# A change to a kernel

A Trainium2 kernel in Tile. Each change is traced through the code before it is run; then its result is given, and at the end why.

## The kernel

This version passes the check below. Parts that the changes do not touch are left out, as marked.

~~~python
from contextlib import ExitStack
import concourse.bass as bass
import concourse.tile as tile
from concourse import mybir
from concourse.bass import ds, ts
from concourse.masks import make_causal_mask, make_identity
from concourse._compat import with_exitstack
F32 = mybir.dt.float32
I32 = mybir.dt.int32
AF = mybir.ActivationFunctionType
ALU = mybir.AluOpType
AX = mybir.AxisListType
ET = mybir.EngineType
PSUM = bass.MemoryType.PSUM
DRAM = bass.MemoryType.DRAM
P = 128
NEG = -1.0e30
BIG = 3.4e38
EPS = 1e-05
HD = 16
TOP_K = 6
NOWHERE = 1 << 20
GROUPS = (2, 4, 2)
SWAP = [(i + HD) % 32 for i in range(32)]
# ... lines 25 to 40 left out
):
    nc = tc.nc
    B, S, D = x.shape
    NT = S // P
    ND = D // P
    E = gate_w.shape[1]
    EH = w1.shape[1] // (E + 2)
    HC = EH // 2
    HR = E * EH
    HS = 2 * EH
    WE = 2 * 2 * EH + 2 * D
    NH = (HR + HS + P - 1) // P
    NHS = NH - HR // P
    assert D == 2 * P and S == 512 and HR % P == 0 and sum(GROUPS) == B
    def rows(j):
        return min(P, HS - j * P)
    const = ctx.enter_context(tc.tile_pool(name="const", bufs=1))
    one = ctx.enter_context(tc.tile_pool(name="one", bufs=1))
    two = ctx.enter_context(tc.tile_pool(name="two", bufs=2))
    three = ctx.enter_context(tc.tile_pool(name="three", bufs=3))
    four = ctx.enter_context(tc.tile_pool(name="four", bufs=4))
    eight = ctx.enter_context(tc.tile_pool(name="eight", bufs=8))
    ten = ctx.enter_context(tc.tile_pool(name="ten", bufs=8))
    many = ctx.enter_context(tc.tile_pool(name="many", bufs=14))
    dram = ctx.enter_context(tc.tile_pool(name="dram", bufs=1, space=DRAM))
    ps_o = ctx.enter_context(tc.tile_pool(name="ps_o", bufs=1, space=PSUM))
    ps = ctx.enter_context(tc.tile_pool(name="ps", bufs=7, space=PSUM))
    xts = {}
    def load_x(b):
        t = two.tile([P, NT, E + D], F32, tag="x", name=f"x_{b}")
        nc.sync.dma_start(out=t[:, :, E:], in_=x[b].rearrange("(t p) d -> p t d", p=P))
        xts[b] = t
    load_x(0)
    wqkv_sb = const.tile([P, ND, 3 * D], F32, name="wqkv_sb")
    nc.scalar.dma_start(out=wqkv_sb, in_=w_qkv.rearrange("(c p) n -> p c n", p=P))
    wout_sb = const.tile([P, ND, D], F32, name="wout_sb")
    nc.sync.dma_start(out=wout_sb, in_=w_out.rearrange("(c p) n -> p c n", p=P))
    gw_sb = const.tile([P, ND, E], F32, name="gw_sb")
    nc.sync.dma_start(out=gw_sb, in_=gate_w.rearrange("(c p) n -> p c n", p=P))
    gb_sb = const.tile([P, E], F32, name="gb_sb")
    nc.sync.dma_start(out=gb_sb, in_=gate_b.partition_broadcast(P))
    b1_sb = const.tile([P, NH], F32, name="b1_sb")
    nc.sync.dma_start(out=b1_sb, in_=b1)
    b3_sb = const.tile([P, NH], F32, name="b3_sb")
    nc.sync.dma_start(out=b3_sb, in_=b3)
    ws13_sb = const.tile([P, ND, 2 * HS], F32, name="ws13_sb")
    for i, w in enumerate((w1, w3)):
        nc.sync.dma_start(
            out=ws13_sb[:, :, ts(i, HS)], in_=w[:, HR:].rearrange("(c p) n -> p c n", p=P)
        )
    ws2_sb = const.tile([P, NHS, D], F32, name="ws2_sb")
# ... lines 92 to 94 left out
    LAST = rows(NHS - 1)
# ... lines 96 to 98 left out
    we_sb = const.tile([P, E * WE], F32, name="we_sb")
    wev = we_sb.rearrange("p (e n) -> p e n", e=E)
    for c in range(ND):
        for i, w in enumerate((w1, w3)):
            nc.sync.dma_start(
                out=wev[:, :, (2 * c + i) * EH : (2 * c + i + 1) * EH],
                in_=w[ts(c, P), :HR].rearrange("p (e n) -> p e n", e=E),
            )
    for c in range(2):
        nc.sync.dma_start(
            out=wev[:HC, :, 4 * EH + c * D : 4 * EH + (c + 1) * D],
            in_=w2[:HR, :].rearrange("(e c p) d -> c p e d", c=2, p=HC)[c],
        )
    nc.sync.dma_start(
        out=wev[HC : HC + 1, :, 4 * EH + D :], in_=b2[:E, :].unsqueeze(0)
    )
    ident = const.tile([P, P], F32, name="ident")
    make_identity(nc, ident)
    none = const.tile([P, E + S], F32, name="none")
    mask = none[:, E:]
    nc.gpsimd.memset(mask[:, : S - P], 0.0)
    nc.vector.memset(none[:, :E].bitcast(I32), NOWHERE)
    make_causal_mask(nc, mask[:, S - P :], NEG)
    par = const.tile([P, 2], F32, name="par")
    nc.vector.tensor_reduce(
        par, ident.rearrange("p (g s i) -> p s g i", s=2, i=HD), AX.XY, ALU.add
    )
    lower = const.tile([P, E, E], F32, name="lower")
    nc.gpsimd.memset(lower, 1.0)
    nc.gpsimd.affine_select(
        out=lower,
        in_=lower,
        pattern=[[1, E], [-1, E]],
        compare_op=ALU.is_gt,
        fill=0.0,
        base=0,
        channel_multiplier=0,
    )
    ones = const.tile([P, P], F32, name="ones")
    nc.gpsimd.memset(ones, 1.0)
    before = const.tile([P, P], F32, name="before")
    nc.gpsimd.affine_select(
        out=before,
        in_=ones,
        pattern=[[1, P]],
        compare_op=ALU.is_gt,
        fill=0.0,
        base=0,
        channel_multiplier=-1,
    )
    kio = const.tile([P, TOP_K], F32, name="kio")
    nc.gpsimd.iota(
        kio, [[1, TOP_K]], base=0, channel_multiplier=0, allow_small_or_imprecise_dtypes=True
    )
    eio = const.tile([P, E], F32, name="eio")
# ... lines 154 to 156 left out
    pio = const.tile([P, 1], F32, name="pio")
# ... lines 158 to 160 left out
    pio6 = const.tile([P, 1], F32, name="pio6")
    nc.gpsimd.iota(
        pio6, [[0, 1]], base=0, channel_multiplier=TOP_K, allow_small_or_imprecise_dtypes=True
    )
    tio = const.tile([P, NT * max(GROUPS)], F32, name="tio")
    nc.gpsimd.iota(
        tio,
        [[P, NT * max(GROUPS)]],
        base=0,
        channel_multiplier=0,
        allow_small_or_imprecise_dtypes=True,
    )
    nhalf = const.tile([P, 1], F32, name="nhalf")
    nc.gpsimd.memset(nhalf, -0.5)
    hbs1 = const.tile([P, NHS], F32, name="hbs1")
    nc.vector.tensor_scalar_mul(hbs1, b1_sb[:, HR // P :], 0.5)
    bs3_sb = b3_sb[:, HR // P :]
    v2 = const.tile([P, NT, 8, 3, HD], F32, name="v2")
    nc.gpsimd.memset(v2, 1.0)
    hTs = []
    for i in range(2):
        t = const.tile([P, 2, P], F32, tag=f"hT{i}", name=f"hT{i}")
        nc.gpsimd.memset(t, 1.0)
        hTs.append(t)
    sh_last = const.tile([P, S], F32, name="sh_last")
    nc.gpsimd.memset(sh_last, 1.0)
    flats = dram.tile([2, HR], F32, tag="flats", name="flats")
    shift = dram.tile([E, 2 * EH], F32, tag="shift", name="shift")
    def shifts():
        for i, b_sb in enumerate((b1_sb, b3_sb)):
            pt = ps.tile([HR // P, P], F32, tag="ps", name=f"bt_{i}")
            nc.tensor.transpose(pt, b_sb[:, : HR // P], ident)
            bt = two.tile([HR // P, P], F32, tag="xgT", name=f"bts_{i}")
            nc.vector.tensor_copy(bt, pt)
            nc.sync.dma_start(out=flats[i].rearrange("(j p) -> j p", p=P), in_=bt)
        later(6, load_shifts)
    def load_shifts():
        lack = ten.tile([E, 2, EH], F32, tag="eT", name="lack")
        nc.sync.dma_start(out=lack, in_=flats.rearrange("i (e n) -> e i n", e=E))
        haves = []
        for c in range(ND):
            have = four.tile([E, 2, EH], F32, tag="yg", name=f"have_{c}")
            for i, w in enumerate((w1, w3)):
                nc.sync.dma_start(
                    out=have[:, i, :],
                    in_=w[(c + 1) * P - 1, :HR].rearrange("(e n) -> e n", e=E),
                )
            haves.append(have)
        def end_shifts():
            for have in haves:
                nc.vector.tensor_sub(lack, lack, have)
            nc.vector.tensor_scalar_mul(lack, lack, 0.5)
            nc.sync.dma_start(out=shift, in_=lack.rearrange("e i n -> e (i n)"))
        later(6, end_shifts)
    def shift_weights(e):
        c = four.tile([P, 2 * EH], F32, tag="yg", name=f"shift_{e}")
        nc.sync.dma_start(out=c, in_=shift[e].partition_broadcast(P))
        w = wev[:, e, : 4 * EH].rearrange("p (c n) -> p c n", c=ND)
        c = c.unsqueeze(1).to_broadcast([P, ND, 2 * EH])
        later(2, lambda: nc.vector.tensor_add(w, w, c))
    def moments(xt, nm):
        st = four.tile([P, nc.vector.BN_STATS_DIM], F32, tag="st", name=f"st_{nm}")
        nc.vector.bn_stats(st, xt)
        mv = four.tile([P, nc.vector.BN_AGGR_DIM], F32, tag="mv", name=f"mv_{nm}")
        nc.vector.bn_aggr(mv, st)
        rstd = four.tile([P, 1], F32, tag="rstd", name=f"rstd_{nm}")
        nc.vector.tensor_scalar_add(mv[:, 1:2], mv[:, 1:2], EPS)
        with tc.high_priority(offset=300):
            nc.gpsimd.tensor_tensor(rstd, mv[:, 1:2], nhalf, ALU.pow)
        return mv, rstd
    def scale(xt, mv, rstd):
        nc.vector.tensor_scalar(xt, xt, mv[:, 0:1], rstd, ALU.subtract, ALU.mult)
    class Group:
        pass
    groups, group_of = [], {}
    for g, n in enumerate(GROUPS):
# ... lines 237 to 240 left out
        o.tiles = n * S * TOP_K // P + E - 1
        assert o.tiles <= P
        o.xs = dram.tile([(E * o.cap) + E * P, E + D], F32, tag=f"xs{g}", name=f"xs_{g}")
        o.ys = dram.tile([n * S * TOP_K, D], F32, tag=f"ys{g}", name=f"ys_{g}")
        o.acc = dram.tile([n * S, D], F32, tag=f"acc{g}", name=f"acc_{g}")
# ... lines 246 to 251 left out
    po_bank = ps_o.tile([P, ND, 2, P], F32, tag="po", name="po")
    clock = {"now": 0}
    due = {}
    def later(n, fn, last=False):
        due.setdefault(clock["now"] + n, ([], []))[last or n > 2].append(fn)
    vals = []
    for i in range(2):
        t = const.tile([P, 3, E], F32, tag=f"vals{i}", name=f"vals{i}")
        nc.gpsimd.tensor_copy(t[:, 1, :], eio)
        vals.append(t)
    def attention(b):
        grp = group_of[b]
        st = {}
        def transpose_x():
            xT = st["xT"] = one.tile([P, ND, S], F32, tag="xT", name=f"xT_{b}")
            for c in range(ND):
                tp = ps.tile([P, S], F32, tag="ps", name=f"xp_{b}_{c}")
                for t in range(NT):
                    nc.tensor.transpose(tp[:, ts(t, P)], xts[b][:, t, E + c * P : E + (c + 1) * P], ident)
                nc.scalar.copy(xT[:, c, :], tp)
        def project_qk(m):
            xT = st["xT"]
            if m == 0:
                st["qT"] = one.tile([P, ND, 2, S], F32, tag="qT", name=f"qT_{b}")
                st["kT"] = one.tile([P, ND, S], F32, tag="kT", name=f"kT_{b}")
            qT, kT = st["qT"], st["kT"]
            for w in range(2):
                pr = ps.tile([P, S], F32, tag="ps", name=f"qk_{b}_{m}_{w}")
                for c in range(ND):
                    nc.tensor.matmul(
                        pr,
                        lhsT=wqkv_sb[:, c, w * D + m * P : w * D + (m + 1) * P],
                        rhs=xT[:, c, :],
                        start=(c == 0),
                        stop=(c == ND - 1),
                    )
                if w == 0:
                    for i in range(2):
                        nc.scalar.mul(qT[:, m, i, :], pr, par[:, i : i + 1])
                else:
                    nc.scalar.copy(kT[:, m, :], pr)
        def project_v():
            xT = st["xT"]
            for t in range(NT):
                pv = ps.tile([P, D], F32, tag="ps", name=f"v_{b}_{t}")
                for c in range(ND):
                    nc.tensor.matmul(
                        pv,
                        lhsT=xT[:, c, ts(t, P)],
                        rhs=wqkv_sb[:, c, 2 * D : 3 * D],
                        start=(c == 0),
                        stop=(c == ND - 1),
                    )
                (nc.scalar.copy if t % 2 else nc.vector.tensor_copy)(
                    v2[:, t, :, ::2, :], pv.rearrange("p (g s i) -> p g s i", s=2, i=HD)
                )
        def scores(q, m, s):
            n = (q + 1) * P
            qT, kT = st["qT"], st["kT"]
            es = []
            nb = four.tile([P, 4], F32, tag="nb", name=f"nb_{b}_{q}_{m}_{s}")
            scs = []
            for r in range(4):
                sc = ps.tile([P, S], F32, tag="ps", name=f"sc_{b}_{q}_{m}_{s}_{r}")
                nc.tensor.matmul(
                    sc[:, :n],
                    lhsT=qT[ts(r, 32), m, s, ts(q, P)],
                    rhs=kT[ts(r, 32), m, :n],
                    start=True,
                    stop=True,
                )
                scs.append(sc)
            for r in range(4):
                e = eight.tile([P, S], F32, tag="e", name=f"e_{b}_{q}_{m}_{s}_{r}")
                nc.vector.tensor_tensor_reduce(
                    out=e[:, :n],
                    in0=scs[r][:, :n],
                    in1=mask[:, S - n :],
                    scale=-0.25,
                    scalar=BIG,
                    op0=ALU.add,
                    op1=ALU.min,
                    accum_out=nb[:, r : r + 1],
                )
                nc.gpsimd.tensor_scalar(
                    e[:, :n], e[:, :n], -1.0, nb[:, r : r + 1], ALU.mult, ALU.add
                )
                es.append(e)
            return es
        def turn_weights(q, m, s, es):
            eTs = []
            for k in range(q + 1):
                tp = ps.tile([P, S], F32, tag="ps", name=f"tp_{b}_{q}_{m}_{s}_{k}")
                for r in range(4):
                    nc.tensor.transpose(tp[:, ts(r, P)], es[r][:, ts(k, P)], ident)
                eT = ten.tile([P, S], F32, tag="eT", name=f"eT_{b}_{q}_{m}_{s}_{k}")
                nc.scalar.activation(eT, tp, AF.Exp)
                eTs.append(eT)
            return eTs
        def weighted_v(q, m, s, eTs, po):
            for k in range(q + 1):
                for r in range(4):
                    nc.tensor.matmul(
                        po[ts(r, 32), s, :],
                        lhsT=v2[:, k, 4 * m + r, s : s + 2, :].rearrange("p h i -> p (h i)"),
                        rhs=eTs[k][:, ts(r, P)],
                        start=(k == 0),
                        stop=(k == q),
                    )
        def normalize(q, m, po, aT):
            nm = f"{b}_{q}_{m}"
            t = []
            for i in range(2):
                a = two.tile([P, P], F32, tag=f"t{i}", name=f"t{i}_{nm}")
                nc.scalar.mul(a, po[:, i, :], par[:, 1:2])
                t.append(a)
            later(1, lambda: divide(nm, m, po, t, aT))
        def divide(nm, m, po, t, aT):
            den = one.tile([P, P], F32, tag="den", name=f"den_{nm}")
            nc.vector.scalar_tensor_tensor(
                t[0], po[:, 1, :], par[:, 0:1], t[0], ALU.mult, ALU.add
            )
            nc.vector.stream_shuffle(den, t[0], SWAP)
            nc.vector.reciprocal(den, den)
            nc.vector.scalar_tensor_tensor(
                t[1], po[:, 0, :], par[:, 0:1], t[1], ALU.mult, ALU.add
            )
            nc.vector.tensor_mul(aT[:, m, :], t[1], den)
        def finish_tokens(t, aT):
            pr = ps.tile([P, D], F32, tag="ps", name=f"pr_{b}_{t}")
            for c in range(ND):
                nc.tensor.matmul(
                    pr,
                    lhsT=aT[:, c, :],
                    rhs=wout_sb[:, c, :],
                    start=(c == 0),
                    stop=(c == ND - 1),
                )
            xt = xts[b]
            nc.vector.tensor_add(xt[:, t, E:], pr, xt[:, t, E:])
            mv, rstd = moments(xt[:, t, E:], f"a_{b}_{t}")
            later(1, lambda: scale(xt[:, t, E:], mv, rstd))
        def transpose_tokens(t):
            tp = ps.tile([P, ND, P], F32, tag="ps", name=f"x1p_{b}_{t}")
            for c in range(ND):
                nc.tensor.transpose(tp[:, c, :], xts[b][:, t, E + c * P : E + (c + 1) * P], ident)
            if t == 0:
                x1Ts[b] = one.tile([P, ND, S], F32, tag="x1T", name=f"x1T_{b}")
            nc.scalar.copy(x1Ts[b][:, :, ts(t, P)], tp)
        def gate(t):
            pl = ps.tile([P, E], F32, tag="ps", name=f"pl_{b}_{t}")
            for c in range(ND):
                nc.tensor.matmul(
                    pl,
                    lhsT=x1Ts[b][:, c, ts(t, P)],
# ... lines 407 to 411 left out
            nmx = two.tile([P, 1], F32, tag="nmx", name=f"nmx_{nm}")
            nc.vector.tensor_reduce(nmx, pl, AX.X, ALU.max, negate=True)
            later(1, lambda: exps(t, pl, nmx))
        def exps(t, pl, nmx):
            nm = f"{b}_{t}"
            ex = two.tile([P, E], F32, tag="ex", name=f"ex_{nm}")
            sm = two.tile([P, 1], F32, tag="sm", name=f"sm_{nm}")
            nc.scalar.activation(ex, pl, AF.Exp, bias=nmx[:, 0:1], accum_out=sm[:, 0:1])
            later(0, lambda: compare(t, ex, sm), last=True)
        def compare(t, ex, sm):
# ... lines 422 to 427 left out
            bi = two.tile(shp, F32, tag="bi", name=f"bi_{nm}")
# ... lines 429 to 432 left out
            gt = one.tile(shp2, F32, tag="ohc", name=f"gt_{nm}")
            eq = one.tile(shp2, F32, tag="eq", name=f"eq_{nm}")
# ... lines 435 to 440 left out
        def choose(t, gt):
            nm = f"{b}_{t}"
            shp = [P, E]
            rank = two.tile(shp, F32, tag="rank", name=f"rank_{nm}")
            nc.vector.tensor_reduce(rank, gt, AX.X, ALU.add)
            sel = two.tile(shp, F32, tag="sel", name=f"sel_{nm}")
            nc.vector.tensor_scalar(sel, rank, TOP_K - 0.5, None, ALU.is_lt)
            st["gate", t] = rank, sel
        def place(t):
# ... lines 450 to 452 left out
            cnt = ps.tile([P, 2, E], F32, tag="ps", name=f"cnt_{nm}")
            for i, w in enumerate((before, ones)):
                nc.tensor.matmul(cnt[:, i, :], lhsT=w, rhs=sel, start=True, stop=True)
            run = four.tile([P, E], F32, tag="run", name=f"run_{nm}")
# ... lines 457 to 467 left out
            oh = two.tile([P, TOP_K, E], F32, tag="oh", name=f"oh_{nm}")
# ... lines 469 to 475 left out
            all3 = one.tile(shp3, F32, tag="all3", name=f"all3_{nm}")
# ... lines 477 to 481 left out
        def keep(t, all3):
            nm = f"{b}_{t}"
            kp = two.tile([P, 3, TOP_K], F32, tag="kp", name=f"kp_{nm}")
            nc.vector.tensor_reduce(kp.rearrange("p i k -> p k i"), all3, AX.X, ALU.add)
            if t == 0:
                kept[b] = eight.tile([P, NT, TOP_K], F32, tag="kept", name=f"kept_{b}")
            nc.vector.tensor_copy(kept[b][:, t], kp[:, 2])
            idi = two.tile([P, TOP_K], I32, tag="idi", name=f"idi_{nm}")
            nc.vector.scalar_tensor_tensor(
                idi, kp[:, 1], float(grp.cap), kp[:, 0], ALU.mult, ALU.add
            )
            st["idi", t] = idi
        def send(t, k0):
            idi = st["idi", t]
            for k in (k0, k0 + 1):
                d = nc.gpsimd.indirect_dma_start(
                    out=grp.xs,
                    out_offset=bass.IndirectOffsetOnAxis(ap=idi[:, k : k + 1], axis=0),
# ... lines 500 to 506 left out
                tc.add_to_no_dep_group(key, d.ins)
        steps = [(q, m, s) for q in range(NT) for m in range(ND) for s in range(2)]
        done = {}
        def front(i):
            if i < len(steps):
                done[i] = scores(*steps[i])
        def back(i):
            add_up(i)
            if 1 <= i <= len(steps):
                done[i - 1] = turn_weights(*steps[i - 1], done[i - 1])
        def add_up(i):
            if not 0 <= i - 2 < len(steps):
                return
            q, m, s = steps[i - 2]
            if s == 0:
                done["po"] = po_bank[:, m]
            if (m, s) == (0, 0):
                done["aT"] = two.tile([P, ND, P], F32, tag="aT", name=f"aT_{b}_{q}")
            weighted_v(q, m, s, done.pop(i - 2), done["po"])
            if s == 1:
                normalize(q, m, done["po"], done["aT"])
            if (m, s) == (ND - 1, 1):
                aT = done["aT"]
                later(3, lambda: finish_tokens(q, aT))
                later(5, lambda: transpose_tokens(q))
                later(6, lambda: gate(q))
                later(10, lambda: place(q))
                for i in range(3):
                    later(13 + i, lambda i=i: send(q, 2 * i))
        first = [transpose_x, lambda: project_qk(0), lambda: project_qk(1), project_v]
        units = [
            (lambda i=i: front(i), lambda i=i: back(i)) for i in range(len(steps) + 2)
        ]
        return first, units
    def shared_units(b):
        grp = group_of[b]
        hs = {}
        def hidden(j):
            n, x1T = rows(j), x1Ts[b]
            pa = ps.tile([P, S], F32, tag="ps", name=f"pa_{b}_{j}")
            pb = ps.tile([P, S], F32, tag="ps", name=f"pb_{b}_{j}")
            for i, acc in enumerate((pa, pb)):
                for c in range(ND):
                    nc.tensor.matmul(
                        acc[:n, :],
                        lhsT=ws13_sb[:, c, i * HS + j * P : i * HS + j * P + n],
                        rhs=x1T[:, c, :],
                        start=(c == 0),
                        stop=(c == ND - 1),
                    )
            ha = ten.tile([P, S], F32, tag="eT", name=f"sha_{b}_{j}")
            nc.scalar.activation(
                ha[:n, :], pa[:n, :], AF.Identity, bias=hbs1[:n, j : j + 1], scale=0.5
            )
            h = sh_last
            if j < NHS - 1:
                h = two.tile([P, S], F32, tag="sh", name=f"sh_{b}_{j}")
            nc.scalar.activation(h[:n, :], ha[:n, :], AF.Tanh)
            hb = ten.tile([P, S], F32, tag="eT", name=f"shb_{b}_{j}")
            nc.vector.scalar_tensor_tensor(
                hb[:n, :], pb[:n, :], bs3_sb[:n, j : j + 1], ha[:n, :], ALU.add, ALU.mult
            )
            hs[j] = h
            later(
                1,
                lambda: nc.vector.scalar_tensor_tensor(
                    h[:n, :], h[:n, :], 1.0, hb[:n, :], ALU.add, ALU.mult
                ),
            )
        def collect(t):
            py = ps.tile([P, D], F32, tag="ps", name=f"spy_{b}_{t}")
            for j in range(NHS):
                n = rows(j) + (j == NHS - 1)
                nc.tensor.matmul(
                    py,
                    lhsT=hs[j][:n, ts(t, P)],
                    rhs=ws2_sb[:n, j, :],
                    start=(j == 0),
                    stop=(j == NHS - 1),
                )
            z = xts[b][:, t, E:]
            nc.vector.tensor_add(z, py, z)
            at = (b - grp.batches[0]) * S + t * P
            nc.sync.dma_start(out=grp.acc[at : at + P, :], in_=z)
        units = [lambda j=j: hidden(j) for j in range(NHS)]
        units += [lambda t=t: collect(t) for t in range(NT)]
        return units
    why = "clamped on the chip, and a count of what it counts"
    def table(grp):
        g = grp.g
        nx = NT * len(grp.batches)
        shp = [P, E, nx]
        cmp = two.tile(shp, F32, tag="xgT", name=f"cmp_{g}")
# ... lines 600 to 605 left out
        n = two.tile([P, E], F32, tag="ntile", name=f"ntile_{g}")
        nc.vector.tensor_reduce(n, cmp, AX.X, ALU.add)
        lo = two.tile([P, E, E], F32, tag="xgT", name=f"lo_{g}")
        nc.vector.tensor_mul(lo, lower, n.unsqueeze(1).to_broadcast([P, E, E]))
        first = four.tile([P, E], F32, tag="first", name=f"first_{g}")
        grp.first = first
        nc.vector.tensor_reduce(first, lo, AX.X, ALU.add)
        past = two.tile([P, E], F32, tag="past", name=f"past_{g}")
        nc.vector.tensor_add(past, first, n)
        nc.vector.tensor_scalar(past, past, pio[:, 0:1], None, ALU.is_le)
        er = two.tile([P, 2], F32, tag="er", name=f"er_{g}")
        nc.vector.tensor_reduce(er[:, 0:1], past, AX.X, ALU.add)
        nc.vector.tensor_mul(past, past, n)
        i0 = two.tile([P, 1], F32, tag="i0", name=f"i0_{g}")
# ... lines 620 to 629 left out
        grp.er = er
        ends = two.tile([1, E], I32, tag="ends", name=f"ends_{g}")
# ... lines 632 to 655 left out
    def spread(grp):
        g = grp.g
        rows_ps = []
        for i in range(2):
            pt = ps.tile([1, P], F32, tag="ps", name=f"pt_{g}_{i}")
            nc.tensor.transpose(pt, grp.er[:, i : i + 1], ident)
            ti = two.tile([1, P], I32, tag=f"ti{i}", name=f"ti_{g}_{i}")
            nc.vector.tensor_copy(ti, pt)
            rows_ps.append(ti)
        grp.te, grp.tr = rows_ps
    def expert_units(grp):
        g = grp.g
        st = {}
        def fetch(j):
            if j >= grp.tiles:
                return
            if j % 4 == 0:
                n = min(4, grp.tiles - j)
                _, st["e"] = nc.values_load_multi_w_load_instructions(
                    grp.te[0:1, j : j + n],
                    engines=[ET.PE, ET.SP],
                    min_val=0,
                    max_val=E - 1,
                    skip_runtime_bounds_check_because=why,
                )
                _, st["r"] = nc.values_load_multi_w_load_instructions(
                    grp.tr[0:1, j : j + n],
                    engines=[ET.SP],
                    min_val=0,
                    max_val=E * grp.cap + (E - 1) * P,
                    skip_runtime_bounds_check_because=why,
                )
            e, r = st["e"][j % 4], st["r"][j % 4]
            pool, tag = (eight, "e") if g == len(groups) - 1 else (three, "xg")
            xg = pool.tile([P, D], F32, tag=tag, name=f"xg_{g}_{j}")
            nc.sync.dma_start(out=xg, in_=grp.xs[ds(r, P), E:])
            at = many.tile([P, 1], F32, tag="yat", name=f"yat_{g}_{j}")
            nc.sync.dma_start(out=at, in_=grp.xs[ds(r, P), ds(e, 1)])
            st["xg", j] = xg, e
            st["at", j] = at
        def turn(j):
            if j - 2 >= grp.tiles:
                return
            tp = ps.tile([P, 4, P], F32, tag="ps", name=f"tb_{g}_{j}")
            if 0 <= j - 2 < grp.tiles:
                h, e = st["h", j - 2]
                for c in range(2):
                    nc.tensor.transpose(tp[:HC, 2 + c, :], h[:, ts(c, HC)], ident)
            if j + 1 < grp.tiles:
                xg = st["xg", j + 1][0]
                for c in range(ND):
                    nc.tensor.transpose(tp[:, c, :], xg[:, ts(c, P)], ident)
            if 0 <= j - 2 < grp.tiles:
                hT = hTs[j % 2]
                nc.scalar.copy(hT[:HC], tp[:HC, 2:, :])
                st["hT", j - 2] = hT
            if j + 1 < grp.tiles:
                xgT = two.tile([P, ND, P], F32, tag="xgT", name=f"xgT_{g}_{j}")
# ... lines 714 to 717 left out
        def up(j):
            e = st["xg", j][1]
            xgT = st["xgT", j]
            pab = ps.tile([P, 2 * EH], F32, tag="ps", name=f"pab_{g}_{j}")
            for c in range(ND):
                nc.tensor.matmul(
                    pab,
                    lhsT=xgT[:, c, :],
                    rhs=we_sb[:, ds(e * WE + c * 2 * EH, 2 * EH)],
                    start=(c == 0),
                    stop=(c == ND - 1),
                )
            h = three.tile([P, EH], F32, tag="h", name=f"h_{g}_{j}")
            nc.scalar.activation(h, pab[:, :EH], AF.Tanh, scale=0.5)
            nc.vector.scalar_tensor_tensor(h, h, 1.0, pab[:, :EH], ALU.add, ALU.mult)
            nc.vector.scalar_tensor_tensor(h, h, 0.5, pab[:, EH:], ALU.mult, ALU.mult)
            st["h", j] = h, e
        def down(j):
            if j < 0:
                return
            hT, e = st["hT", j], st["h", j][1]
            py = ps.tile([P, D], F32, tag="ps", name=f"py_{g}_{j}")
            for c in range(2):
                nc.tensor.matmul(
                    py,
                    lhsT=hT[: HC + c, c, :],
                    rhs=we_sb[: HC + c, ds(e * WE + 4 * EH + c * D, D)],
                    start=(c == 0),
                    stop=(c == 1),
                )
            y = three.tile([P, D], F32, tag="y", name=f"y_{g}_{j}")
            nc.scalar.copy(y, py)
            d = nc.gpsimd.indirect_dma_start(
                out=grp.ys,
                out_offset=bass.IndirectOffsetOnAxis(ap=st["at", j].bitcast(I32), axis=0),
                in_=y,
                in_offset=None,
                bounds_check=len(grp.batches) * S * TOP_K - 1,
                oob_is_err=False,
            )
            key = f"rows_{g}"
            tc.declare_no_dep(d.ins, group=key, reason="a token's six rows are different rows")
            tc.add_to_no_dep_group(key, d.ins)
        ahead = 6 if g == len(groups) - 1 else 3
        def start():
            for j in range(ahead):
                fetch(j)
            turn(-1)
        units = [start]
        for j in range(grp.tiles + 3):
            def unit(j=j):
                fetch(j + ahead)
                turn(j)
                if j < grp.tiles:
                    up(j)
                down(j - 3)
            units.append(unit)
        return units
    def combine_units(grp):
        tiles = [(b, t) for b in grp.batches for t in range(NT)]
        st = {}
        def load(i):
            if i >= len(tiles):
                return
            b, t = tiles[i]
            at = (b - grp.batches[0]) * S + t * P
            pool, tag = (four, "yg") if grp.g else (three, "o")
            o = pool.tile([P, D], F32, tag=tag, name=f"o_{b}_{t}")
            nc.sync.dma_start(out=o, in_=grp.acc[at : at + P, :])
            yk = []
            for k in range(0, TOP_K, 2):
                pool, tag = (ten, "eT") if grp.g else (four, "yg")
                if grp is groups[-1] and i % 2:
                    pool, tag = eight, "e"
                y2 = pool.tile([P, 2, D], F32, tag=tag, name=f"yg_{b}_{t}_{k}")
                nc.sync.dma_start(
                    out=y2,
                    in_=grp.ys[at * TOP_K : (at + P) * TOP_K, :].rearrange(
                        "(p k) d -> p k d", k=TOP_K
                    )[:, k : k + 2, :],
                )
                yk += [y2[:, 0, :], y2[:, 1, :]]
            st[i] = o, yk
        def total(i):
            b, t = tiles[i]
            o, yk = st.pop(i)
            for k, y in enumerate(yk):
                nc.vector.scalar_tensor_tensor(
                    o, y, kept[b][:, t, k : k + 1], o, ALU.mult, ALU.add
                )
            st["last", i] = o, *moments(o, f"f_{b}_{t}")
        def leave(i):
            if i < 0:
                return
            b, t = tiles[i]
            o, mv, rstd = st.pop(("last", i))
            scale(o, mv, rstd)
            nc.sync.dma_start(out=out[b, ts(t, P), :], in_=o)
        ahead = 2 if grp is groups[-1] else 1
        units = [lambda: [load(i) for i in range(ahead)]]
        for i in range(len(tiles)):
            units.append(lambda i=i: (load(i + ahead), total(i), leave(i - 1)))
        units.append(lambda: leave(len(tiles) - 1))
        return units
    parts = [attention(b) for b in range(B)]
    line, sent = [], {}
    def nothing():
        pass
    def add(fn, behind=nothing):
        line.append((fn, behind))
    for fn in parts[0][0]:
        add(fn)
    rest = []
    for b in range(B):
        own = parts[b][1]
        for i, (fn, behind) in enumerate(own[:-2]):
            if i >= 7 and rest:
                add(lambda fn=fn, also=rest.pop(0): (fn(), also()), behind)
            else:
                add(fn, behind)
        nxt = parts[b + 1][0] if b + 1 < B else [nothing] * 4
        add(lambda a=own[-2][0], c=nxt[0]: (a(), c()), own[-2][1])
        add(lambda a=own[-1][0], c=nxt[1]: (a(), c()), own[-1][1])
        sent[b] = len(line) - 1 + 15
        add(nxt[2])
# ... lines 843 to 846 left out
    for _ in range(14):
# ... lines 848 to 850 left out
    LEAD = 7
    starts = [sent[g.batches[-1]] for g in groups]
    beside = {}
    def put(at, fn):
        beside.setdefault(min(at, len(line)), []).append(fn)
    put(6, shifts)
    for e in range(E):
        put(22 + e, lambda e=e: shift_weights(e))
    for g, grp in enumerate(groups):
# ... lines 860 to 890 left out
_INS = ["x", "w_qkv", "w_out", "gate_w", "gate_b", "w1", "w3", "w2", "b1", "b3", "b2"]
def kernel(**inputs):
# ... lines 893 to 897 left out
    def units(routed, shared):
        return np.concatenate([routed.reshape(-1, d), shared]).T
    def columns(routed, shared):
        a = np.concatenate([routed.reshape(-1), shared])
        return np.pad(a, (0, -a.size % P)).reshape(-1, P).T
# ... lines 903 to 919 left out
    for name in _INS:
        a = np.ascontiguousarray(given[name])
        arrays[f"in_{name}"] = a
        args.append(
            nc.dram_tensor(
# ... lines 925 to 927 left out
    o = nc.dram_tensor("out_0", f["attn_x"].shape, F32, kind="ExternalOutput").ap()
# ... lines 929 to 933 left out
~~~

## The check

Each version is built for the chip and then run in the instruction-level simulator with its race detector on. The run must end, and the outputs must be finite and agree with the reference within bounds. A version can fail by a data race, a semaphore race, a deadlock, NaN or inf, wrong values, a read of memory that it has not written, or a refusal by the build. The simulator fills memory that was never written with NaN and refuses most reads of bytes that still belong to an earlier tile. Tile gives a tile its slot at its first write; tiles of one tag take their slots in the order in which the code first writes them, while other ready work may be reordered; a deadlock over slots is found when the kernel is built.

## Change 1, to the kernel above

~~~diff
--- before.py
+++ after.py
@@ -60,7 +60,8 @@
     three = ctx.enter_context(tc.tile_pool(name="three", bufs=3))
     four = ctx.enter_context(tc.tile_pool(name="four", bufs=4))
     eight = ctx.enter_context(tc.tile_pool(name="eight", bufs=8))
-    ten = ctx.enter_context(tc.tile_pool(name="ten", bufs=8))
+    six = ctx.enter_context(tc.tile_pool(name="six", bufs=6))
+    wide = ctx.enter_context(tc.tile_pool(name="wide", bufs=2))
     many = ctx.enter_context(tc.tile_pool(name="many", bufs=14))
     dram = ctx.enter_context(tc.tile_pool(name="dram", bufs=1, space=DRAM))
     ps_o = ctx.enter_context(tc.tile_pool(name="ps_o", bufs=1, space=PSUM))
@@ -123,6 +124,19 @@
     nc.vector.tensor_reduce(
         par, ident.rearrange("p (g s i) -> p s g i", s=2, i=HD), AX.XY, ALU.add
     )
+    row = const.tile([P, 2], F32, name="row")
+    for i in range(2):
+        nc.vector.tensor_reduce(
+            row[:, i : i + 1],
+            ident.rearrange("p (g i) -> p g i", i=2 * HD)[:, :, HD - HD * i : HD - HD * i + 1],
+            AX.XY,
+            ALU.add,
+        )
+    tops = []
+    for i in range(2):
+        t = const.tile([P, 4, 2 * HD], F32, tag=f"top{i}", name=f"top{i}")
+        nc.gpsimd.memset(t, 0.0)
+        tops.append(t)
     lower = const.tile([P, E, E], F32, name="lower")
     nc.gpsimd.memset(lower, 1.0)
     nc.gpsimd.affine_select(
@@ -182,6 +196,7 @@
         t = const.tile([P, 2, P], F32, tag=f"hT{i}", name=f"hT{i}")
         nc.gpsimd.memset(t, 1.0)
         hTs.append(t)
+    unread = const.tile([P, S], F32, name="unread")
     sh_last = const.tile([P, S], F32, name="sh_last")
     nc.gpsimd.memset(sh_last, 1.0)
     flats = dram.tile([2, HR], F32, tag="flats", name="flats")
@@ -195,7 +210,7 @@
             nc.sync.dma_start(out=flats[i].rearrange("(j p) -> j p", p=P), in_=bt)
         later(6, load_shifts)
     def load_shifts():
-        lack = ten.tile([E, 2, EH], F32, tag="eT", name="lack")
+        lack = two.tile([E, 2, EH], F32, tag="sha", name="lack")
         nc.sync.dma_start(out=lack, in_=flats.rearrange("i (e n) -> e i n", e=E))
         haves = []
         for c in range(ND):
@@ -273,7 +288,7 @@
             xT = st["xT"]
             if m == 0:
                 st["qT"] = one.tile([P, ND, 2, S], F32, tag="qT", name=f"qT_{b}")
-                st["kT"] = one.tile([P, ND, S], F32, tag="kT", name=f"kT_{b}")
+                st["kT"] = one.tile([P, ND, 2, S], F32, tag="kT", name=f"kT_{b}")
             qT, kT = st["qT"], st["kT"]
             for w in range(2):
                 pr = ps.tile([P, S], F32, tag="ps", name=f"qk_{b}_{m}_{w}")
@@ -285,11 +300,17 @@
                         start=(c == 0),
                         stop=(c == ND - 1),
                     )
-                if w == 0:
-                    for i in range(2):
+                for i in range(2):
+                    if w == 0:
                         nc.scalar.mul(qT[:, m, i, :], pr, par[:, i : i + 1])
-                else:
-                    nc.scalar.copy(kT[:, m, :], pr)
+                    else:
+                        nc.scalar.activation(
+                            kT[:, m, i, :],
+                            pr,
+                            AF.Identity,
+                            bias=row[:, i : i + 1],
+                            scale=par[:, i : i + 1],
+                        )
         def project_v():
             xT = st["xT"]
             for t in range(NT):
@@ -308,53 +329,73 @@
         def scores(q, m, s):
             n = (q + 1) * P
             qT, kT = st["qT"], st["kT"]
-            es = []
-            nb = four.tile([P, 4], F32, tag="nb", name=f"nb_{b}_{q}_{m}_{s}")
             scs = []
             for r in range(4):
                 sc = ps.tile([P, S], F32, tag="ps", name=f"sc_{b}_{q}_{m}_{s}_{r}")
                 nc.tensor.matmul(
                     sc[:, :n],
                     lhsT=qT[ts(r, 32), m, s, ts(q, P)],
-                    rhs=kT[ts(r, 32), m, :n],
+                    rhs=kT[ts(r, 32), m, s, :n],
                     start=True,
                     stop=True,
                 )
                 scs.append(sc)
+            return scs
+        def largest(q, m, s, scs):
+            n = (q + 1) * P
             for r in range(4):
-                e = eight.tile([P, S], F32, tag="e", name=f"e_{b}_{q}_{m}_{s}_{r}")
                 nc.vector.tensor_tensor_reduce(
-                    out=e[:, :n],
+                    out=unread[:, :n],
                     in0=scs[r][:, :n],
                     in1=mask[:, S - n :],
-                    scale=-0.25,
+                    scale=-1.0,
                     scalar=BIG,
                     op0=ALU.add,
                     op1=ALU.min,
-                    accum_out=nb[:, r : r + 1],
-                )
-                nc.gpsimd.tensor_scalar(
-                    e[:, :n], e[:, :n], -1.0, nb[:, r : r + 1], ALU.mult, ALU.add
-                )
-                es.append(e)
-            return es
-        def turn_weights(q, m, s, es):
-            eTs = []
+                    accum_out=tops[s][:, r, HD - HD * s : HD - HD * s + 1],
+                )
+        def subtract(q, m, s):
+            tp = ps.tile([P, P], F32, tag="ps", name=f"top_{b}_{q}_{m}_{s}")
+            nc.tensor.transpose(tp, tops[s].rearrange("p r i -> p (r i)"), ident)
+            own = st["qT"][:, m, s, ts(q, P)]
+            nc.vector.tensor_add(own, tp, own)
+        def weights(q, m, s):
+            qT, kT = st["qT"], st["kT"]
+            wT = wide.tile([P, 4, S], F32, tag="wT", name=f"wT_{b}_{q}_{m}_{s}")
+            n = (q + 1) * P
+            sks = [
+                ps.tile([P, S], F32, tag="ps", name=f"st_{b}_{q}_{m}_{s}_{r}") for r in range(4)
+            ]
             for k in range(q + 1):
-                tp = ps.tile([P, S], F32, tag="ps", name=f"tp_{b}_{q}_{m}_{s}_{k}")
                 for r in range(4):
-                    nc.tensor.transpose(tp[:, ts(r, P)], es[r][:, ts(k, P)], ident)
-                eT = ten.tile([P, S], F32, tag="eT", name=f"eT_{b}_{q}_{m}_{s}_{k}")
-                nc.scalar.activation(eT, tp, AF.Exp)
-                eTs.append(eT)
-            return eTs
-        def weighted_v(q, m, s, eTs, po):
+                    nc.tensor.matmul(
+                        sks[r][:, ts(k, P)],
+                        lhsT=kT[ts(r, 32), m, s, ts(k, P)],
+                        rhs=qT[ts(r, 32), m, s, ts(q, P)],
+                        start=True,
+                        stop=True,
+                    )
+            for r in range(4):
+                nc.scalar.activation(wT[:, r, :n], sks[r][:, :n], AF.Exp, scale=0.25)
+            last = wT[:, :, ts(q, P)]
+            with tc.high_priority(offset=300):
+                nc.gpsimd.affine_select(
+                    out=last,
+                    in_=last,
+                    pattern=[[0, 4], [1, P]],
+                    compare_op=ALU.is_ge,
+                    fill=0.0,
+                    base=0,
+                    channel_multiplier=-1,
+                )
+            return wT
+        def weighted_v(q, m, s, wT, po):
             for k in range(q + 1):
                 for r in range(4):
                     nc.tensor.matmul(
                         po[ts(r, 32), s, :],
                         lhsT=v2[:, k, 4 * m + r, s : s + 2, :].rearrange("p h i -> p (h i)"),
-                        rhs=eTs[k][:, ts(r, P)],
+                        rhs=wT[:, r, ts(k, P)],
                         start=(k == 0),
                         stop=(k == q),
                     )
@@ -371,11 +412,11 @@
             nc.vector.scalar_tensor_tensor(
                 t[0], po[:, 1, :], par[:, 0:1], t[0], ALU.mult, ALU.add
             )
+            nc.vector.scalar_tensor_tensor(
+                t[1], po[:, 0, :], par[:, 0:1], t[1], ALU.mult, ALU.add
+            )
             nc.vector.stream_shuffle(den, t[0], SWAP)
             nc.vector.reciprocal(den, den)
-            nc.vector.scalar_tensor_tensor(
-                t[1], po[:, 0, :], par[:, 0:1], t[1], ALU.mult, ALU.add
-            )
             nc.vector.tensor_mul(aT[:, m, :], t[1], den)
         def finish_tokens(t, aT):
             pr = ps.tile([P, D], F32, tag="ps", name=f"pr_{b}_{t}")
@@ -509,11 +550,15 @@
         done = {}
         def front(i):
             if i < len(steps):
-                done[i] = scores(*steps[i])
+                scs = scores(*steps[i])
+            if 1 <= i <= len(steps):
+                subtract(*steps[i - 1])
+            if i < len(steps):
+                largest(*steps[i], scs)
         def back(i):
             add_up(i)
             if 1 <= i <= len(steps):
-                done[i - 1] = turn_weights(*steps[i - 1], done[i - 1])
+                done[i - 1] = weights(*steps[i - 1])
         def add_up(i):
             if not 0 <= i - 2 < len(steps):
                 return
@@ -554,7 +599,7 @@
                         start=(c == 0),
                         stop=(c == ND - 1),
                     )
-            ha = ten.tile([P, S], F32, tag="eT", name=f"sha_{b}_{j}")
+            ha = two.tile([P, S], F32, tag="sha", name=f"sha_{b}_{j}")
             nc.scalar.activation(
                 ha[:n, :], pa[:n, :], AF.Identity, bias=hbs1[:n, j : j + 1], scale=0.5
             )
@@ -562,15 +607,14 @@
             if j < NHS - 1:
                 h = two.tile([P, S], F32, tag="sh", name=f"sh_{b}_{j}")
             nc.scalar.activation(h[:n, :], ha[:n, :], AF.Tanh)
-            hb = ten.tile([P, S], F32, tag="eT", name=f"shb_{b}_{j}")
             nc.vector.scalar_tensor_tensor(
-                hb[:n, :], pb[:n, :], bs3_sb[:n, j : j + 1], ha[:n, :], ALU.add, ALU.mult
+                ha[:n, :], pb[:n, :], bs3_sb[:n, j : j + 1], ha[:n, :], ALU.add, ALU.mult
             )
             hs[j] = h
             later(
                 1,
                 lambda: nc.vector.scalar_tensor_tensor(
-                    h[:n, :], h[:n, :], 1.0, hb[:n, :], ALU.add, ALU.mult
+                    h[:n, :], h[:n, :], 1.0, ha[:n, :], ALU.add, ALU.mult
                 ),
             )
         def collect(t):
@@ -686,8 +730,7 @@
                     skip_runtime_bounds_check_because=why,
                 )
             e, r = st["e"][j % 4], st["r"][j % 4]
-            pool, tag = (eight, "e") if g == len(groups) - 1 else (three, "xg")
-            xg = pool.tile([P, D], F32, tag=tag, name=f"xg_{g}_{j}")
+            xg = six.tile([P, D], F32, tag="xg", name=f"xg_{g}_{j}")
             nc.sync.dma_start(out=xg, in_=grp.xs[ds(r, P), E:])
             at = many.tile([P, 1], F32, tag="yat", name=f"yat_{g}_{j}")
             nc.sync.dma_start(out=at, in_=grp.xs[ds(r, P), ds(e, 1)])
@@ -745,7 +788,7 @@
                     start=(c == 0),
                     stop=(c == 1),
                 )
-            y = three.tile([P, D], F32, tag="y", name=f"y_{g}_{j}")
+            y = six.tile([P, D], F32, tag="y", name=f"y_{g}_{j}")
             nc.scalar.copy(y, py)
             d = nc.gpsimd.indirect_dma_start(
                 out=grp.ys,
@@ -758,7 +801,7 @@
             key = f"rows_{g}"
             tc.declare_no_dep(d.ins, group=key, reason="a token's six rows are different rows")
             tc.add_to_no_dep_group(key, d.ins)
-        ahead = 6 if g == len(groups) - 1 else 3
+        ahead = 5
         def start():
             for j in range(ahead):
                 fetch(j)
@@ -781,22 +824,22 @@
                 return
             b, t = tiles[i]
             at = (b - grp.batches[0]) * S + t * P
-            pool, tag = (four, "yg") if grp.g else (three, "o")
-            o = pool.tile([P, D], F32, tag=tag, name=f"o_{b}_{t}")
-            nc.sync.dma_start(out=o, in_=grp.acc[at : at + P, :])
-            yk = []
-            for k in range(0, TOP_K, 2):
-                pool, tag = (ten, "eT") if grp.g else (four, "yg")
-                if grp is groups[-1] and i % 2:
-                    pool, tag = eight, "e"
-                y2 = pool.tile([P, 2, D], F32, tag=tag, name=f"yg_{b}_{t}_{k}")
-                nc.sync.dma_start(
-                    out=y2,
-                    in_=grp.ys[at * TOP_K : (at + P) * TOP_K, :].rearrange(
-                        "(p k) d -> p k d", k=TOP_K
-                    )[:, k : k + 2, :],
-                )
-                yk += [y2[:, 0, :], y2[:, 1, :]]
+            rows = grp.ys[at * TOP_K : (at + P) * TOP_K, :].rearrange("(p k) d -> p k d", k=TOP_K)
+            if grp.g:
+                pool, tag = ((wide, "wT"), (one, "qT"), (wide, "wT"), (one, "kT"))[i % 4]
+                t = pool.tile([P, 8, D], F32, tag=tag, name=f"yg_{b}_{t}")
+                o = t[:, TOP_K, :]
+                nc.sync.dma_start(out=o, in_=grp.acc[at : at + P, :])
+                nc.sync.dma_start(out=t[:, :TOP_K, :], in_=rows)
+                yk = [t[:, k, :] for k in range(TOP_K)]
+            else:
+                o = two.tile([P, D], F32, tag="o", name=f"o_{b}_{t}")
+                nc.sync.dma_start(out=o, in_=grp.acc[at : at + P, :])
+                yk = []
+                for k in range(0, TOP_K, 2):
+                    y2 = four.tile([P, 2, D], F32, tag="yg", name=f"yg_{b}_{t}_{k}")
+                    nc.sync.dma_start(out=y2, in_=rows[:, k : k + 2, :])
+                    yk += [y2[:, 0, :], y2[:, 1, :]]
             st[i] = o, yk
         def total(i):
             b, t = tiles[i]
@@ -813,7 +856,7 @@
             o, mv, rstd = st.pop(("last", i))
             scale(o, mv, rstd)
             nc.sync.dma_start(out=out[b, ts(t, P), :], in_=o)
-        ahead = 2 if grp is groups[-1] else 1
+        ahead = 3 if grp.g else 1
         units = [lambda: [load(i) for i in range(ahead)]]
         for i in range(len(tiles)):
             units.append(lambda i=i: (load(i + ahead), total(i), leave(i - 1)))
~~~

### Trace

1. Hunks in order.
- Pool `ten` (8 slots) is replaced by `six` (6) and `wide` (2).
- New constants `row` [128,2], `tops` 2×[128,4,32], `unread` [128,512].
- `lack` moves to tag "sha" in `two`.
- `kT` becomes [128,2,2,512], written by an Identity activation with pointer bias `row` and pointer scale `par`.
- `scores` is split into `scores`, `largest`, `subtract`, `weights`; new "ps" tiles `top_*`, `st_*`; new tag "wT".
- `weighted_v` reads `wT`; `divide` reorders one VectorE line.
- `front`/`back` call the new functions.
- `hidden` uses "sha" and writes `ha` in place instead of `hb`.
- "xg" and "y" go to `six`; expert `ahead` is 5.
- `combine_units.load` borrows "wT", "qT", "wT", "kT" for groups 1 and 2; tag "o" moves to `two`; `ahead` is 3.

2. SBUF, bytes per partition. Freed: "e" 8×2048 = 16384, "eT" 16384, one "o" slot 1024; total 33792. Added: "wT" 2×8192 = 16384, "kT" +4096, "sha" 2×2048 = 4096, "xg" 3072→6144 (+3072), "y" +3072, `unread` 2048, `tops` 1024, `row` about 32; total 33824. Net growth is about 32 bytes. E and EH are not printed, so the total cannot be formed. A combine tile [128,8,256] is 8192 bytes, equal to "wT", "qT" and new "kT", so no tag grows.

3. Values of `row` and `kT`. `row[:,0]` sums column 16 of each 32-group of `ident`: 1 where p%32 = 16. `row[:,1]` is 1 where p%32 = 0. `par[:,s]` is 1 on the 16 rows of half s. So `kT[:,m,0]` holds k on rows 0–15, 1 on row 16, 0 elsewhere. `qT[:,m,0]` is 0 on row 16 at first, so `scores` gives the plain dot product. All of `kT[:, m, i, :]` is written before use.

4. The maximum. `largest` accumulates min of −(s+mask) = −max into `tops[s][:, r, 16-16s]`. After the transpose, partition r·32+16 (s=0) or r·32 (s=1) holds −max per query; other partitions hold the memset zeros. `tensor_add(own, tp, own)` places −max on the row where `kT` holds 1. The matmul in `weights` then gives s−max, and `Exp, scale=0.25` matches the former 0.25·(s−max). Is `own` ever modified before its `scores`? Each (q,m,s) slice is scored at step i and modified at step i+1, once. `tops[s]` alternates: `subtract(i-1)` reads `tops[1-s]` while `largest(i)` writes `tops[s]`. The accumulator target is a [128,1] fp32 SBUF operand, legal.

5. Masked entries. In the diagonal block future keys pass through Exp unmasked, as exp(0.25·(s_future − max_causal)). Does this overflow? It takes a difference above about 350. The input scale is not printed; for 16-term dot products of projected unit-scale inputs the difference is some tens. `affine_select` keeps `j − p >= 0` (query ≥ key) and fills 0.0 elsewhere, in SBUF, so GpSimd touches no PSUM. `weighted_v` reads `wT[:, r, ts(k,P)]` for k ≤ q, all inside `wT[:, r, :n]`, written by the activation.

6. PSUM banks. In `weights` each row tile r has its own tile `sks[r]`, so different row tiles never share a bank. Within `sks[r]` each matmul has `start=True, stop=True` on disjoint columns; the Trainium skill, PSUM — Partial Sum Buffer, states that such a start clears bits and not data, which does no harm where nothing accumulates.

7. "ps" slots, 7. `front(i)`: four `sc` plus `top` = 5 first written on TensorE. `top` is freed by the VectorE add, `sc` by `largest`, which follow on VectorE and need nothing further from TensorE. `back(i)`: `sks[0..2]` can take free slots, `sks[3]` needs a release by `largest`. `largest` depends only on earlier matmuls. A `pl` is held across `later(1, exps)`: at worst 4 `sks` + 1 held = 5 ≤ 7. No cycle forms here.

8. Tag "wT" in attention: `back(i)` runs `add_up(i)`, consuming the tile of step i−2, before `weights(i-1)` writes a new one. Two slots suffice.

9. Tag "sha", 2 slots. `lack` is written at tick 12 (`put(6, shifts)`, `later(6, ...)`) and last read at tick 18. The first `hidden` comes from `rest` with `i >= 7` of batch 1: line index 4+16+4+7, about 31. Each `ha` lives one tick. In `hidden`, Tanh reads `ha` before the in-place write, a dependency Tile tracks; values equal the former `hb`.

10. Tag "xg", 6 slots, `ahead = 5`. `start` fetches 0–4 and `turn(-1)` reads 0. Unit j fetches j+5 with j+1..j+4 live: 5 tiles. It fits.

11. Combine for groups 1 and 2, `ahead = 3`. Tags by index: 0 wT, 1 qT, 2 wT, 3 kT, 4 wT, 5 qT. The opening unit loads 0, 1, 2, filling both "wT" slots and the "qT" slot. Unit i is `(load(i + ahead), total(i), leave(i - 1))`. Unit 0: load 3 (kT), total 0. Unit 1: `load(4)` on "wT" is written first, while tiles 0 and 2 hold both slots. Tile 0 now contains `o = t[:, TOP_K, :]`, last read by `nc.sync.dma_start(out=out[...], in_=o)` in `leave(0)`, written later in the same unit and issued on the same engine. Is this a cycle? `load(4)` waits for tile 0's release, which waits for that store. The store depends on `scale(o, mv, rstd)` and `total(0)`, neither of which depends on `load(4)`. Tile fixes the order among first writes of one tag and may reorder other ready work, so the store can be placed ahead of the waiting load. Unit 2: `load(5)` waits on `leave(1)`; the last, `load(15)` on "kT", waits on `leave(11)`. The pattern is the same each trip: four live tiles over four slots, release independent of the waiter.

12. Does combine for group 1 share these tags with live attention? If `load(1)` on "qT" or `load(3)` on "kT" were written during a batch's attention, it would wait for that batch's end, and "wT" would hold up `weights`. The placement lies in lines 860 to 890, left out. `starts` puts group 1's experts after batch 5 is sent; its tile count 4·512·6/128 + E − 1 exceeds 96 units, against about 40 lines for batches 6 and 7. That count points to combine 1 following attention. Between groups 1 and 2 each tile's release depends only on its own `total` and `leave`.

13. Rebinding `t` in `load` happens after `at` is computed, and `total`/`leave` read `b, t` again from `tiles[i]`. Plane 7 of the tile is unwritten and unread. The local `rows` shadows the function only inside `load`. Group 0 keeps "yg" (3 tiles per load) and "o" drops to 2 slots: `load(i+1)` waits for `leave(i-1)`, independent work, as in step 11. Lines in `table`, `turn` and `gate` are left out; none printed names `ten`.

14. Weighing. The arithmetic closes in steps 3–5. The riskiest new access is `load(i + ahead)` onto a full tag, closed by `leave(i - 1)` not depending on it; a slot deadlock through the unseen placement or tight SBUF remain possible. The forecast is a pass.

Verdict before the run: it passes the check (chance of passing: 62 in 100).

### Result

The version passed the check.

## Why change 1 passed

A near version failed with a data race:

~~~text
PsumBankConflict: PSUM bank conflict (core 0): PE WRITE(st_0_0_0_0_0_269) and the earlier PE WRITE(st_0_0_0_0_0_269) both use PSUM bank 5, partitions 0-31, and nothing orders them: the earlier instruction is PE instruction #34 and engine PE is only synchronized with PE instructions through #33. PSUM collision: two Tensor Engine matmuls from different row tiles (stationary operands at SBUF partitions 0 and 32, tiling mode 32x128) write the same PSUM bank quadrant (partitions 0-127 and 0-127) without ordering. The PE array runs different row tiles of one tiling mode concurrently; on trn2 this is NRT error 1004 (PSUM_COLLISION) at 4 or more fp32 columns per matmul and silently wrong sums at 1-2 [cut]
~~~

From that version to this one (the hunks that bear on the fault; 9 others are left out):

~~~diff
--- before.py
+++ after.py
@@ -362,10 +362,13 @@
         def weights(q, m, s):
             qT, kT = st["qT"], st["kT"]
-            eTs = {}
-            for k in (q, *range(q)):
-                sk = ps.tile([P, 4, P], F32, tag="ps", name=f"st_{b}_{q}_{m}_{s}_{k}")
+            wT = wide.tile([P, 4, S], F32, tag="wT", name=f"wT_{b}_{q}_{m}_{s}")
+            n = (q + 1) * P
+            sks = [
+                ps.tile([P, S], F32, tag="ps", name=f"st_{b}_{q}_{m}_{s}_{r}") for r in range(4)
+            ]
+            for k in range(q + 1):
                 for r in range(4):
                     nc.tensor.matmul(
-                        sk[:, r, :],
+                        sks[r][:, ts(k, P)],
                         lhsT=kT[ts(r, 32), m, s, ts(k, P)],
                         rhs=qT[ts(r, 32), m, s, ts(q, P)],
~~~

The most fragile place is the new matmul loop in `weights`. Its operands `kT[ts(r, 32), m, s, ts(k, P)]` and `qT[ts(r, 32), ...]` start at SBUF partitions 0, 32, 64 and 96. The four values of r are therefore four row tiles, each writing PSUM partitions 0-127.

The rule is in the Trainium skill, PSUM — Partial Sum Buffer, and the message agrees with it: unordered matmuls from different row tiles of one tiling mode must not write one bank quadrant. On trn2 that raises error 1004 at 4 or more fp32 columns, and these matmuls write 128.

The near version wrote `sk[:, r, :]` of one tile `[P, 4, P]`. That is 4×128×4 = 2048 bytes per partition, a single bank. The message names `st_0_0_0_0_0`, bank 5, and stationary operands at partitions 0 and 32, which are r = 0 and r = 1 of the first step.

This version builds `sks` as four `[P, S]` tiles, each a full 2048-byte bank and live together, and writes `sks[r][:, ts(k, P)]`. Each bank receives only one row tile. Its k blocks use disjoint columns with `start=True, stop=True`, so the cleared bits harm nothing. `scores` is protected the same way, with one `sc` tile per r.

The pass comes from the simulator; the chip was not run.

The trace in hindsight. Step 6 decided it: each r has its own `sks[r]`. Step 14 named the combine load as riskiest instead.

Step 2 is false in "Net growth is about 32 bytes". It omits the removed tag "nb", 4 slots × 16 = 64 bytes. With `row` at 8 bytes and no padding counted, 33800 are added and 33856 freed, a shrink of 56.

Step 5's "some tens" was a guess. The ticks in step 9 and the placement in step 12 rested on left-out lines.

The result settles that SBUF fits, that the build finds no slot deadlock on "ps", "wT", "qT", "kT" or "sha", and that the unmasked Exp caused no failure on these inputs.

To carry over. When a change adds matmuls whose operands are 32-partition slices at different start partitions and whose outputs cover the same PSUM partitions, check that each slice writes its own PSUM tile. Disjoint columns of one 2 KiB bank do not separate row tiles.
